# A change to a kernel

A Trainium2 kernel in raw Bass. Each change is traced through the code before it is run; then its result is given, and at the end why.

## The inputs

The reference program's inputs, by name, type and shape:

~~~text
x: float32 [1250, 512]
src: int32 [20000]
dst: int32 [20000]
edge_attr_4: float32 [20000, 4]
edge_attr_8: float32 [20000, 8]
L0_gnn_Wq: float32 [512, 512]
L0_gnn_Wk: float32 [512, 512]
L0_gnn_Wv: float32 [512, 512]
L0_gnn_Wo: float32 [512, 512]
L0_gnn_ln1_g: float32 [512]
L0_gnn_ln1_b: float32 [512]
L0_gnn_ln2_g: float32 [512]
L0_gnn_ln2_b: float32 [512]
L0_gnn_W1: float32 [512, 256]
L0_gnn_b1: float32 [256]
L0_gnn_W2: float32 [256, 512]
L0_gnn_b2: float32 [512]
L0_ffn_gate_w: float32 [8, 512]
L0_ffn_gate_b: float32 [8]
L0_ffn_w1: float32 [8, 512, 2048]
L0_ffn_b1: float32 [8, 2048]
L0_ffn_w2: float32 [8, 2048, 512]
L0_ffn_b2: float32 [8, 512]
L1_gnn_W_up0: float32 [128, 128]
L1_gnn_W_up1: float32 [128, 128]
L1_gnn_W_mlp1: float32 [8, 64]
L1_gnn_W_mlp2: float32 [64, 64]
L1_gnn_W_mlp3: float32 [64, 64]
L1_gnn_W_mlp4: float32 [64, 512]
L1_gnn_W_out0: float32 [256, 128]
L1_gnn_W_out1: float32 [256, 128]
L1_ffn_Wr_sp: float32 [512, 8]
L1_ffn_br_sp: float32 [8]
L1_ffn_Wr_fq: float32 [512, 8]
L1_ffn_br_fq: float32 [8]
L1_ffn_Ws1: float32 [512, 256]
L1_ffn_bs1: float32 [256]
L1_ffn_Ws2: float32 [256, 512]
L1_ffn_bs2: float32 [512]
L1_ffn_W1_sp: float32 [8, 512, 256]
L1_ffn_b1_sp: float32 [8, 256]
L1_ffn_W2_sp: float32 [8, 256, 512]
L1_ffn_b2_sp: float32 [8, 512]
L1_ffn_W1_fq: float32 [8, 512, 256]
L1_ffn_b1_fq: float32 [8, 256]
L1_ffn_W2_fq: float32 [8, 256, 512]
L1_ffn_b2_fq: float32 [8, 512]
~~~

## The kernel

This version passes the check below. Parts that the changes do not touch are left out, as marked.

~~~python
import math
from contextlib import ExitStack
import concourse.bass as bass
from concourse import mybir
F32 = mybir.dt.float32
F16 = mybir.dt.float16
F32R = mybir.dt.float32r
I32 = mybir.dt.int32
U32 = mybir.dt.uint32
ALU = mybir.AluOpType
ACT = mybir.ActivationFunctionType
X_AXIS = mybir.AxisListType.X
NODES, DIM, EDGES = 1250, 512, 20000
P = 125
# ... lines 15 to 21 stand in the diff
ECOLS = EMAIN + 1
FILLS = 4
BATCH = 16
GROUP = LANES * EPP
GROUPS = (EDGES + BLOCKS * (GROUP - 1)) // GROUP
GROUPS += GROUPS % 2
ETILES = GROUPS * EPP
SLOTS = ETILES * LANES
QUADS = -(-GROUPS // 4)
# ... lines 31 to 45 left out
TT1 = (NODES + EXPERTS * (LANES - 1)) // LANES
TT1 += TT1 % 2
ROWS1 = TT1 * LANES
# ... lines 49 to 51 left out
class Chain:
    def __init__(self, engine, done):
        self.engine, self.done, self.n = engine, done, 0
    def __call__(self, instruction):
        instruction.then_inc(self.done, 1)
        self.n += 1
        self.engine.wait_ge(self.done, self.n)
def gnn_moe_gnn_moe(nc, I, out):
# ... lines 60 to 91 left out
    with top:
        sb = tile_in(top)
        X = sb("X", [P, TILES, DIM])
        FT = sb("FT", [128, KC, NODES])
        ident = sb("ident", [128, 128])
        ones = sb("ones", [128, 128])
        before = sb("before", [128, 128])
        earlier = sb("earlier", [128, 128])
# ... lines 100 to 109 stand in the diff
                w_in = sems_in(st)("wq_in", "wk_in", "wv_in")
                consts, blanked, fill_ready, filled = sems_in(st)("consts_ready", "tails_blank", "fill_ready", "rec_filled")
                routed, rows_ready, totals, recs_ready, pos_ready = sems_in(st)(
                    "routed", "rows_ready", "totals_ready", "recs_ready", "positions_ready")
                scattered = sems_in(st)("recs_scattered0", "recs_scattered1")
                stats_done, root_done, applied, turned, turned_moved = sems_in(st)(
                    "ln_stats", "ln_root", "ln_applied", "x_turned", "turned_moved")
# ... lines 117 to 119 left out
                srcI, dstI = sb("srcI", [LANES, ECOLS], I32), sb("dstI", [LANES, ECOLS], I32)
                a4, a8 = sb("a4", [LANES, ECOLS, 4]), sb("a8", [LANES, ECOLS, 8])
                pos, recs = sb("pos", [LANES, ECOLS], I32), sb("recs", [LANES, ECOLS, REC])
                dstF, dst16, posF = sb("dstF", [LANES, ECOLS]), sb("dst16", [LANES, ECOLS], F16), sb("posF", [LANES, ECOLS])
                slotI, tileI = sb("slotI", [LANES, ECOLS], I32), sb("tileI", [LANES, ECOLS], I32)
                ge, oh, cum, again = (sb("ge", [LANES, BLOCKS + 1, ECOLS], F16), sb("oh", [LANES, BLOCKS, ECOLS], F16),
                                      sb("cum", [LANES, BLOCKS, ECOLS], F16), sb("again", [LANES, BLOCKS, ECOLS], F16))
# ... lines 127 to 132 stand in the diff
                EDGE_PARTS = [(0, 24), (24, 72), (72, ECOLS)]
                stats, mv = sb("stats", [P, TILES, 6]), sb("mv", [P, TILES, 2])
                root, rstd = sb("root", [P, TILES]), sb("rstd", [P, TILES])
                HT, QT = FT, sb("QT", [128, 2, NODES])
                W = [sb(f"Wqkv{i}", [128, KC, DIM]) for i in range(3)]
                ps = pb("ps", [128, 8, 512])
                TOTALS = (6, 7)
# ... lines 140 to 142 left out
                def main_part(ap):
                    return ap[0:EMAIN * LANES].rearrange("(p c) -> p c", p=LANES)
                def main_rows(ap):
                    return ap[0:EMAIN * LANES, :].rearrange("(p c) f -> p c f", p=LANES)
                with nc.Block() as block:
                    @block.sync
                    def _(sp):
                        sp.dma_start(dstI[:, 0:EMAIN], main_part(I["dst"])).then_inc(dst_in, 16)
                        sp.wait_ge(blanked, 1)
                        sp.dma_start(dstI[0:ETAIL, EMAIN:], I["dst"][EMAIN * LANES:].rearrange("(p c) -> p c", c=1)).then_inc(dst_in, 16)
                        sp.dma_start(srcI[:, 0:EMAIN], main_part(I["src"])).then_inc(src_in, 16)
                        sp.dma_start(srcI[0:ETAIL, EMAIN:], I["src"][EMAIN * LANES:].rearrange("(p c) -> p c", c=1)).then_inc(src_in, 16)
                        sp.wait_ge(fill_ready, 1)
                        whole = rec_dram.rearrange("(p c) w -> p c w", p=LANES)
# ... lines 157 to 159 left out
                        for tile, name in ((a4, "edge_attr_4"), (a8, "edge_attr_8")):
                            sp.dma_start(tile[:, 0:EMAIN, :], main_rows(I[name])).then_inc(attr_in, 16)
                            sp.dma_start(tile[0:ETAIL, EMAIN, :], I[name][EMAIN * LANES:, :]).then_inc(attr_in, 16)
# ... lines 163 to 174 left out
                    def _(pool):
                        nc.gpsimd.memset(srcI[:, EMAIN:], 0)
                        nc.gpsimd.memset(dstI[:, EMAIN:], -1)
                        nc.gpsimd.memset(a4[:, EMAIN, :], 0.0)
                        nc.gpsimd.memset(a8[:, EMAIN, :], 0.0).then_inc(blanked, 1)
                        nc.gpsimd.memset(ident[:], 0.0)
                        nc.gpsimd.memset(before[:], 0.0)
# ... lines 182 to 187 stand in the diff
                        pool.wait_ge(consts, 1)
                        nc.gpsimd.affine_select(out=before[:], in_=before[:], compare_op=ALU.is_ge, fill=1.0,
                                                base=0, pattern=[[-1, 128]], channel_multiplier=1)
                        nc.gpsimd.affine_select(out=ident[:], in_=ident[:], compare_op=ALU.not_equal, fill=1.0,
                                                base=0, pattern=[[-1, 128]], channel_multiplier=1)
                        nc.gpsimd.affine_select(out=earlier[:], in_=earlier[:], compare_op=ALU.is_ge, fill=1.0,
                                                base=0, pattern=[[1, 128]], channel_multiplier=-1).then_inc(consts, 1)
                        pool.wait_ge(filled, 16 * FILLS)
                        pool.wait_ge(recs_ready, 5)
                        for c in range(ECOLS):
# ... lines 198 to 200 left out
                            rows_of = LANES if c < EMAIN else ETAIL
                            batch = c // BATCH
                            if c % BATCH == 0 and batch >= 2:
                                pool.wait_ge(scattered[batch % 2], 16 * BATCH * (batch // 2))
# ... lines 205 to 207 left out
                        for b in range(2):
                            mine = sum(1 for c in range(ECOLS) if c // BATCH % 2 == b)
                            pool.wait_ge(scattered[b], 16 * mine)
                    @block.vector
                    def _(dve):
# ... lines 213 to 215 left out
                        nc.vector.memset(ge[:, BLOCKS, :], 0.0)
# ... lines 217 to 223 left out
                        for b in range(BLOCKS):
                            last = nc.vector.tensor_scalar(ge[:, b, :], dst16[:], float(P * (b // 2) + HALFB * (b % 2)), None, ALU.is_ge)
                        step(last)
                        step(nc.vector.tensor_tensor(oh[:], ge[:, 0:BLOCKS, :], ge[:, 1:BLOCKS + 1, :], ALU.subtract))
# ... lines 228 to 233 left out
                        step(nc.vector.tensor_scalar(gI[:], ps[:, TOTALS[1], 0:BLOCKS], float(GROUP - 1), None, ALU.add))
# ... lines 235 to 237 left out
                        step(nc.vector.tensor_tensor_scan(start[:], ones[:, 0:BLOCKS], grp[:], 0.0, ALU.mult, ALU.add))
                        step(nc.vector.tensor_tensor(start[:], start[:], grp[:], ALU.subtract))
                        step(nc.vector.scalar_tensor_tensor(out=base[:], in0=start[:], scalar=float(GROUP),
                                                            in1=ps[:, TOTALS[0], 0:BLOCKS], op0=ALU.mult, op1=ALU.add))
                        for c0, c1 in EDGE_PARTS:
                            mine, wide = slice(c0, c1), [LANES, BLOCKS, c1 - c0]
                            step(nc.vector.tensor_tensor(tmp[:, :, mine], cum[:, :, mine], base[:].unsqueeze(2).to_broadcast(wide), ALU.add))
# ... lines 245 to 247 left out
                            step(nc.vector.tensor_scalar(tileI[:, mine], slotI[:, mine], int(math.log2(LANES)), None, ALU.arith_shift_right))
                            step(nc.vector.tensor_scalar(slotI[:, mine], slotI[:, mine], LANES - 1, None, ALU.bitwise_and))
# ... lines 250 to 253 left out
                        for t in range(TILES):
                            last = nc.vector.bn_stats(stats[:, t, :], X[:, t, :])
                        step(last)
                        for t in range(TILES):
                            last = nc.vector.bn_aggr(mv[:, t, :], stats[:, t, :])
                        last.then_inc(stats_done, 1)
                        dve.wait_ge(root_done, 1)
                        step(nc.vector.reciprocal(rstd[:], root[:]))
# ... lines 262 to 268 stand in the diff
                                step(nc.vector.scalar_tensor_tensor(out=sums[:], in0=every, scalar=start[:, b:b + 1], in1=sums[:],
                                                                    op0=ALU.is_ge, op1=ALU.add))
                        nc.vector.memset(blockI[:, 0:1], 0)
                        step(nc.vector.tensor_tensor(blockI[:, 1:], odd[:], even[:], ALU.add))
                        step(nc.vector.tensor_scalar(turnI[:, 1:], blockI[:, 1:], 1.0, None, ALU.add))
                        step(nc.vector.memset(region4[:], 0))
                        step(nc.vector.tensor_scalar(region4[:, 0:GROUPS], blockI[:, 1:], REGIONS - 1, None, ALU.bitwise_and))
                        in_quad = region4[:].rearrange("p (q k) -> p q k", k=4)
                        step(nc.vector.tensor_copy(quadI[:], in_quad[:, :, 3]))
                        for k in (2, 1, 0):
                            step(nc.vector.scalar_tensor_tensor(out=quadI[:], in0=quadI[:], scalar=float(REGIONS), in1=in_quad[:, :, k],
                                                                op0=ALU.mult, op1=ALU.add))
                        step(nc.vector.tensor_scalar(even[:], even[:], float(P - HALFB), None, ALU.mult))
                        step(nc.vector.scalar_tensor_tensor(out=low[:], in0=odd[:], scalar=float(HALFB), in1=even[:],
                                                            op0=ALU.mult, op1=ALU.add))
                        step(nc.vector.tensor_tensor(grp[:], start[:], grp[:], ALU.add))
                        step(nc.vector.tensor_scalar(endI[:], grp[:], float(EPP), float(CRING), ALU.mult, ALU.add))
                        for m in range(KC * len(CHUNKS)):
# ... lines 287 to 289 left out
                            for half in range(2):
                                mine, others = slice(DK * half, DK * (half + 1)), slice(DK * (1 - half), DK * (2 - half))
                                last = nc.vector.tensor_tensor(KT[others, 2 * j + half, c0:c0 + cn], ps[mine, n % 8, 0:cn],
                                                               KT[mine, 2 * j + half, c0:c0 + cn].bitcast(F32), ALU.subtract)
                            last.then_inc(moved, 1)
                    @block.tensor
                    def _(pe):
                        pe.wait_ge(consts, 2)
                        pe.wait_ge(rows_ready, 1)
                        nc.tensor.matmul(ps[:, TOTALS[0], 0:BLOCKS], before[:], rows[:], start=True, stop=True)
                        nc.tensor.matmul(ps[:, TOTALS[1], 0:BLOCKS], ones[:], rows[:], start=True, stop=True).then_inc(totals, 1)
# ... lines 301 to 325 left out
                    def _(act):
# ... lines 327 to 336 left out
                        for n, (which, j, c0, cn) in enumerate(jobs):
# ... lines 338 to 343 left out
                            elif which == 1:
                                for half in range(2):
                                    mine = slice(DK * half, DK * (half + 1))
                                    nc.scalar.activation(KT[mine, 2 * j + half, c0:c0 + cn], ps[mine, n % 8, 0:cn], ACT.Copy
                                                         ).then_inc(upper_moved, 1)
                            else:
                                nc.scalar.activation(V[:, j, :], ps[:P, n % 8, :], ACT.Copy).then_inc(v_moved, 1)
# ... lines 351 to 424 left out
        def query_tiles(stack):
# ... lines 426 to 430 left out
            def stage(sp, i):
                if not isinstance(i, int) or i > 0:
# ... lines 433 to 436 left out
            def split(pool, i, par):
                pool.wait_ge(q_loaded, 32 * (i + 1))
                if not isinstance(i, int):
                    pool.wait_ge(tiles_scored, i - 1)
                    pool.sem_inc(tick, 1)
                nc.gpsimd.tensor_copy(QS[par][:, 0, :, 0:P], QF[:]).then_inc(upper_ready, 1)
                pool.wait_ge(upper_ready, 2 * i + 1)
                nc.gpsimd.tensor_tensor(QS[par][:, 1, :, 0:P], QF[:], QS[par][:, 0, :, 0:P].bitcast(F32),
                                        ALU.subtract).then_inc(upper_ready, 1)
# ... lines 446 to 452 stand in the diff
            with ExitStack() as st:
                sb, pb = tile_in(st), bank_in(st)
                RECS = sb("recs_in", [128, ETILES, REC])
                loaded, numbered, cleared, steps, hot, counted, logged, evicted, zeroed, tick = sems_in(st)(
                    "recs_loaded", "nodes_numbered", "cleared", "steps", "one_hots_ready", "counted", "logged",
                    "evicted", "zeroed", "tick")
                (granted,) = sems_in(st)("region_granted")
                nodes16 = sb("nodes16", [128, HALFN], F16)
                srcI, parityI = sb("srcI", [128, ETILES], I32), sb("parityI", [128, ETILES], I32)
                halfS, local, key16 = sb("halfS", [128, ETILES]), sb("local", [128, ETILES]), sb("key16", [128, GROUPS, EPP], F16)
# ... lines 463 to 465 left out
                def groups(engine, body):
                    with engine.Fori(0, GROUPS // AHEAD) as r:
                        for k in range(AHEAD):
                            body(AHEAD * r + k, k)
                    for g in range(GROUPS // AHEAD * AHEAD, GROUPS):
                        body(g, g % AHEAD)
                with nc.Block() as block:
                    @block.sync
                    def _(sp):
                        sp.dma_start(RECS[:], rec_dram.rearrange("(p c) w -> p c w", p=128)).then_inc(loaded, 16)
                        stage(sp, 0)
# ... lines 477 to 481 left out
                    def _(pool):
                        nc.gpsimd.memset(least[:], 2.0 ** -60)
                        nc.gpsimd.iota(nodes16[:], pattern=[[1, HALFN]], base=0, channel_multiplier=0,
                                       allow_small_or_imprecise_dtypes=True).then_inc(numbered, 1)
                        def grant(g, k):
                            turn = pool.value_load(turnI[0:1, bass.ds(g + 1, 1)], min_val=1, max_val=BLOCKS)
# ... lines 488 to 490 left out
                        split(pool, 0, 0)
                    @block.vector
                    def _(dve):
# ... lines 494 to 496 left out
                        nc.vector.tensor_tensor(local[:].rearrange("p (g t) -> p g t", t=EPP),
                                                RECS[:, :, 1].rearrange("p (g t) -> p g t", t=EPP),
                                                low[:].unsqueeze(2).to_broadcast([128, GROUPS, EPP]), ALU.subtract)
# ... lines 500 to 506 left out
                        def one_hots(g, k):
                            n = EPP * g
                            dve.wait_ge(granted, g + 1)
                            dve.sem_inc(tick, 1)
                            dve.wait_ge(counted, n + EPP)
                            nc.vector.tensor_tensor(ohD[:, EPP * k:EPP * (k + 1), :],
                                                    nodes16[:, 0:2 * HALFB].unsqueeze(1).to_broadcast([128, EPP, 2 * HALFB]),
                                                    key16[:, bass.ds(g, 1), :].rearrange("p a t -> p (a t)")
                                                    .unsqueeze(2).to_broadcast([128, EPP, 2 * HALFB]), ALU.is_equal)
                            for t in range(EPP):
                                last = nc.vector.tensor_scalar(ohS[:, EPP * k + t, :], nodes16[:], halfS[:, bass.ds(n + t, 1)],
                                                               None, ALU.is_equal)
                            last.then_inc(hot, 1)
                        groups(dve, one_hots)
                    @block.tensor
# ... lines 522 to 547 stand in the diff
                        act.sem_inc(evicted, REGIONS)
                        for b in range(BLOCKS):
                            i, half = b // 2, b % 2
                            rows = HALFB if half == 0 else P - HALFB
                            first = REGION * (b % REGIONS)
                            if b < BLOCKS - 1:
                                end = act.value_load(endI[0:1, b:b + 1], min_val=CRING, max_val=ETILES + CRING)
# ... lines 555 to 557 left out
                            for odd in range(2):
                                nc.scalar.activation(LA[HALFB * half:HALFB * half + rows, i, odd:NODES:2],
                                                     ps[HALFB * odd:HALFB * odd + rows, first:first + HALFN], ACT.Ln,
                                                     bias=least[HALFB * odd:HALFB * odd + rows, :], scale=4.0).then_inc(logged, 1)
                            if b + REGIONS < BLOCKS:
# ... lines 563 to 565 left out
        def attend(KT, V, LA, T, QS, tiles_scored, q_split, stage, split):
            with ExitStack() as st:
# ... lines 568 to 572 left out
                S = sb("S", [P, 2, NODES])
# ... lines 574 to 587 left out
                with nc.Block() as block:
                    @block.sync
                    def _(sp):
                        stage(sp, 1)
                        with sp.Fori(1, TILES // 2) as r:
                            for par in range(2):
                                stage(sp, 2 * r + par)
                    @block.gpsimd
                    def _(pool):
                        split(pool, 1, 1)
                        with pool.Fori(1, TILES // 2) as r:
                            for par in range(2):
                                split(pool, 2 * r + par, par)
                    @block.tensor
                    def _(pe):
                        def scores(par, h, pairs):
                            if h == 0:
                                pe.wait_ge(q_split[par], pairs)
                            for c0, cn in CHUNKS:
                                for part in range(2):
                                    last = nc.tensor.matmul(score_ps[:P, c0:c0 + cn], QS[par][:, part, h, 0:P],
                                                            KT[:, h, c0:c0 + cn], start=part == 0, stop=part == 1)
# ... lines 610 to 619 left out
                        def values(par, q, part):
                            for s in range(TILES // 2 * part, TILES // 2 * (part + 1)):
                                for half in range(2):
                                    last = nc.tensor.matmul(out_ps[DK * half:DK * (half + 1), par, P * q:P * (q + 1)],
                                                            V[:, s, DK * (2 * q + half):DK * (2 * q + half + 1)],
# ... lines 625 to 628 left out
                        def spread_inverse(par, tiles):
                            pe.wait_ge(inverse, 3 * tiles)
# ... lines 631 to 661 left out
                        with pe.Fori(1, TILES // 2 - 1) as r:
# ... lines 663 to 669 left out
                    def _(dve):
                        def deepen(i):
                            nc.vector.scalar_tensor_tensor(out=LA[:, i, :], in0=LA[:, i, :], scalar=2.5e28, in1=LA[:, i, :],
                                                           op0=ALU.mult, op1=ALU.min).then_inc(deepened, 1)
                        def mask(n, par, h, pairs):
# ... lines 675 to 678 left out
                            nc.vector.tensor_tensor_reduce(
                                out=S[:, h % 2, :], in0=score_ps[:P, 0:NODES], in1=LA[:, 2 * pairs - 2 + par, :],
# ... lines 681 to 727 left out
                    def _(act):
# ... lines 729 to 757 left out
                        with act.Fori(1, TILES // 2 - 1) as r:
# ... lines 759 to 1045 left out
        def edge_layers(stack, inputs, banks):
# ... lines 1047 to 1054 left out
            def where(step):
                r, rest = divmod(step, 8)
                stage, x = divmod(rest, 2)
                batch = 2 * r + x
                cols = 64 * min(8, ETILES - 8 * batch)
                return r, stage, x, batch, cols
            def on_pe(pe, step):
                r, stage, x, batch, cols = where(step)
# ... lines 1063 to 1066 left out
                if 4 * r + stage > 0:
                    pe.wait_ge(out[x], 4 * r + stage)
                if stage == 0:
                    tiles = cols // 64
                    last = nc.tensor.transpose(banks[x][0:REC * tiles, 0:128],
                                               RECS[:, 8 * batch:8 * batch + tiles, :].rearrange("p t w -> p (t w)"), ident[:])
                elif stage == 1:
# ... lines 1074 to 1077 left out
                else:
                    src = (h1, h2)[stage - 2]
                    last = nc.tensor.matmul(banks[x][:, 0:cols], W[stage - 1][:], src[:, x, 0:cols], start=True, stop=True)
                last.then_inc(done[x], 1)
            def on_act(act, step):
                r, stage, x, batch, cols = where(step)
                if batch >= ECHUNKS:
                    return
                act.wait_ge(done[x], 4 * r + stage + 1)
                if stage == 0:
                    used = REC * cols // 64
                    nc.scalar.activation(fT[0:used, x, :], banks[x][0:used, 0:128], ACT.Copy).then_inc(out[x], 1)
                else:
                    if stage == 3 and batch >= 4:
                        act.wait_ge(stored[batch % 4], 16 * (batch // 4))
                    dst = (h1[:, x, 0:cols], h2[:, x, 0:cols], h3[:, batch % 4, 0:cols])[stage - 1]
                    nc.scalar.activation(dst, banks[x][:, 0:cols], ACT.Silu, scale=scales[stage - 1]).then_inc(out[x], 1)
# ... lines 1095 to 1102 left out
        def place_choices(N, best, bestI, weight, slot_in, slot_out, sync_work, edges):
            with ExitStack() as st:
# ... lines 1105 to 1121 left out
                base, node, nodeF = (sb("base", [P, TILES, 2]), sb("node", [P, TILES, 2], I32),
# ... lines 1123 to 1130 left out
                with nc.Block() as block:
# ... lines 1132 to 1138 left out
                    def _(pool):
# ... lines 1140 to 1144 left out
                        nc.gpsimd.iota(node[:], pattern=[[P, TILES], [NODES, 2]], base=EXPERTS * ROWS0,
                                       channel_multiplier=1).then_inc(numbered, 1)
                        pool.wait_ge(bases_ready, 1)
                        for t in range(TILES):
# ... lines 1149 to 1153 left out
                            step(nc.gpsimd.tensor_tensor(mine, mine, base[:, t, :], ALU.add))
# ... lines 1155 to 1163 left out
                    def _(dve):
# ... lines 1165 to 1168 left out
                        e8 = count[:P, 0:EXPERTS].unsqueeze(1).to_broadcast(wide)
# ... lines 1170 to 1184 left out
                        step(nc.vector.scalar_tensor_tensor(out=base[:], in0=idxF[:], scalar=float(ROWS0), in1=nodeF[:],
# ... lines 1186 to 1301 left out
        def experts0(first):
            with ExitStack() as st:
# ... lines 1304 to 1323 left out
                with nc.Block() as block:
# ... lines 1325 to 1335 left out
                    def _(sp):
# ... lines 1337 to 1340 left out
                        with sp.Fori(0, EXPERTS // 2 - 1) as r:
# ... lines 1342 to 1357 left out
                    def _(pool):
# ... lines 1359 to 1365 left out
                        with pool.Fori(0, EXPERTS // 2 - 1) as r:
# ... lines 1367 to 1370 left out
                    def _(pe):
# ... lines 1372 to 1377 left out
                        def turn(r, b):
                            e = 2 * r + b
                            pe.wait_ge(x_loaded[b], 32 * (r + 1))
                            for c in range(2):
                                if not (isinstance(r, int) and e == 0):
# ... lines 1383 to 1424 left out
                        with pe.Fori(1, PAIRS - 1) as r:
# ... lines 1426 to 1431 left out
                    def _(act):
# ... lines 1433 to 1448 left out
                        with act.Fori(0, EXPERTS - 1) as e:
# ... lines 1450 to 1453 left out
                    def _(dve):
                        dve.sem_inc(y_free, 2)
                        dve.wait_ge(b_ready, 2)
                        with dve.Fori(0, EXPERTS // 2) as r:
# ... lines 1458 to 1467 left out
        def send_rows(stack, picks):
# ... lines 1469 to 1500 left out
            def all_stored(engine):
                engine.wait_ge(stored, 32 * TILES)
# ... lines 1503 to 1561 left out
                        nc.vector.bn_aggr(mv[:, t, :], st6[:, t, :]).then_inc(stats_done, 1)
                        between(t)
                        dve.wait_ge(root_done, t + 1)
                        step(nc.vector.reciprocal(rstd[:, t:t + 1], root[:, t:t + 1]))
                        nc.vector.scalar_tensor_tensor(out=shift[:, t:t + 1], in0=mv[:, t, 0:1], scalar=-1.0,
                                                       in1=rstd[:, t:t + 1], op0=ALU.mult, op1=ALU.mult).then_inc(scaled, 1)
            return load, first_added, store, fetch, all_stored, on_pe, on_act, on_dve
# ... lines 1569 to 1574 stand in the diff
                RECS = sb("RECS", [128, ETILES, REC])
                (recs_loaded,) = sems_in(st)("recs_loaded")
                arrived = sems_in(st)(*[f"rows_arrived{t}" for t in range(BATCH)])
                h3_in = sems_in(st)("hidden_in0", "hidden_in1")
                (w_loaded, w_scaled, cleared, local, weighed, products, summed, taken, idx_ready, numbered, one_hots, weighted,
                 tick) = sems_in(st)(
                    "w4_loaded", "w4_scaled", "sums_cleared", "locals_ready", "edge_weights_done", "products_ready", "tile_summed",
# ... lines 1582 to 1584 left out
                srcI = sb("srcI", [128, ETILES], I32)
                local_dst = sb("local_dst", [128, GROUPS + BATCH // EPP, EPP])
                idx = sb("idx", [128, 2, BATCH], I32)
                rows = sb("rows", [128, BATCH, DIM])
                lane = sb("lane", [128, HALFB])
                oh, ohy = sb("oh", [128, 2, BATCH, HALFB]), sb("ohy", [128, OHY, 4, HALFB])
                prod = sb("prod", [128, 2, 8, MUL])
# ... lines 1592 to 1604 stand in the diff
                        load_mix(sp)
                        first_added(sp)
                        sp.dma_start(RECS[:], rec_dram.rearrange("(p c) w -> p c w", p=128)).then_inc(recs_loaded, 16)
                        for half in range(2):
                            sp.dma_start(W4[EHID * half:EHID * (half + 1), :], I["L1_gnn_W_mlp4"]).then_inc(w_loaded, 16)
                        for c in range(ECHUNKS):
                            if c == 2:
                                store_rows(sp)
                            if c >= 2:
                                sp.wait_ge(weighed, BATCH // 2 * (c - 1))
                            cols = 64 * min(BATCH, ETILES - BATCH * c)
                            sp.dma_start(h3[:, c % 2, 0:cols], h3_dram[:, 512 * c:512 * c + cols]).then_inc(h3_in[c % 2], 16)
                    @block.gpsimd
                    def _(pool):
                        nc.gpsimd.iota(lane[:], pattern=[[1, HALFB]], base=0, channel_multiplier=0,
                                       allow_small_or_imprecise_dtypes=True).then_inc(numbered, 1)
                        pool.sem_inc(products, BATCH)
# ... lines 1622 to 1624 left out
                        def gather(g, par, tiles):
                            nc.gpsimd.tensor_copy(idx[:, par, 0:tiles], srcI[:, bass.ds(BATCH * g, tiles)]).then_inc(idx_ready, 1)
                            pool.wait_ge(idx_ready, g + 2)
                            pool.sem_inc(tick, 1)
                            for t in range(tiles):
                                pool.wait_ge(products, BATCH * g + t + 1)
# ... lines 1631 to 1637 left out
                    def _(pe):
                        def weigh(g, par, pair):
                            if pair == 0:
                                pe.wait_ge(h3_in[par], 16 * (g // 2 + 1) if isinstance(g, int) else 8 * g + 16 - 8 * par)
                            pe.wait_ge(products, BATCH * g + 2 * pair + BATCH - 2)
# ... lines 1643 to 1647 left out
                        def sum_tile(t):
                            first, last_of = t % EPP == 0, t % EPP == EPP - 1
                            bank, ohs, pr = t // EPP % 2, ohy[:, t % OHY], prod[:, t % 2]
# ... lines 1651 to 1663 left out
                        pe.wait_ge(w_loaded, 32)
                        pe.wait_ge(w_scaled, 2)
                        weigh(0, 0, 0)
                        def work(g, par, tiles):
                            for t in range(tiles):
                                n = BATCH * g + t
                                if t % 2 == 0:
# ... lines 1671 to 1677 stand in the diff
                                if t % EPP == 0:
                                    pe.wait_ge(taken, BATCH // EPP * g + t // EPP + 1)
                                sum_tile(t)
                        rounds(pe, work)
                    @block.scalar
                    def _(act):
                        def work(g, par, tiles):
                            act.wait_ge(one_hots, g + 1)
                            act.sem_inc(tick, 1)
                            for t in range(tiles):
                                act.wait_ge(summed, BATCH * g + t + 1 + BATCH - OHY)
                                act.sem_inc(tick, 1)
                                for i in range(4):
                                    last = nc.scalar.activation(ohy[:, t % OHY, i, :], oh[:, par, t, :], ACT.Copy,
                                                                scale=RECS[:, bass.ds(BATCH * g + t, 1), 4 + i])
# ... lines 1693 to 1697 left out
                    def _(dve):
                        def take_sums(g1, bank):
                            block = dve.value_load(blockI[0:1, bass.ds(g1, 1)], min_val=0, max_val=BLOCKS - 1)
                            dve.wait_ge(summed, EPP * g1 + BATCH)
                            dve.wait_ge(taken, g1 + 1)
                            sums = MSG[:, bass.ds(block, 1), :].rearrange("p a n -> p (a n)")
                            nc.vector.tensor_tensor(sums, sums, acc[:, bank, :], ALU.add).then_inc(taken, 1)
                        def mark(batch, par, tiles):
                            wide = [128, tiles, HALFB]
                            dst = local_dst[:, bass.ds(BATCH // EPP * batch, tiles // EPP), :].rearrange("p g t -> p (g t)")
                            nc.vector.tensor_tensor(oh[:, par, 0:tiles], lane[:].unsqueeze(1).to_broadcast(wide),
                                                    dst.unsqueeze(2).to_broadcast(wide), ALU.is_equal).then_inc(one_hots, 1)
# ... lines 1710 to 1712 left out
                        def between(t):
                            if t < (BLOCKS - FIRST) // CLEAR:
                                nc.vector.memset(MSG[:, FIRST + CLEAR * t:FIRST + CLEAR * (t + 1), :], 0.0).then_inc(cleared, 1)
                            elif t == BLOCKS // CLEAR - 1:
                                dve.wait_ge(recs_loaded, 16)
                                nc.vector.tensor_copy(srcI[:], RECS[:, :, 0]).then_inc(idx_ready, 1)
                                nc.vector.memset(local_dst[:, GROUPS:, :], -1.0)
                                nc.vector.tensor_tensor(local_dst[:, 0:GROUPS], RECS[:, :, 1].rearrange("p (g t) -> p g t", t=EPP),
                                                        low[:].unsqueeze(2).to_broadcast([128, GROUPS, EPP]), ALU.subtract
                                                        ).then_inc(local, 1)
                            elif t == BLOCKS // CLEAR:
# ... lines 1724 to 1728 left out
                            elif t == BLOCKS // CLEAR + 1:
                                dve.wait_ge(numbered, 1)
                                dve.wait_ge(local, 1)
                                mark(0, 0, BATCH)
                        mix_on_dve(dve, between)
                        dve.wait_ge(cleared, (BLOCKS - FIRST) // CLEAR)
                        dve.sem_inc(summed, BATCH)
                        dve.sem_inc(weighted, BATCH)
                        dve.sem_inc(taken, 1)
                        def work(g, par, tiles):
                            for t in range(tiles):
                                n = BATCH * g + t
                                dve.wait_ge(summed, n + BATCH - 1)
                                dve.wait_ge(weighed, BATCH // 2 * g + t // 2 + 1)
                                dve.wait_ge(arrived[t], 16 * (g + 1))
                                pr = prod[:, t % 2, :, :]
                                w = w_ps[:, t % 4, :].rearrange("p (b c) -> p b c", c=MUL)
                                s = rows[:, t, :].rearrange("p (b c) -> p b c", c=MUL)
                                nc.vector.tensor_tensor(pr[:, 0:2, :], w[:, 0:2, :], s[:, 0:1, :].to_broadcast([128, 2, MUL]), ALU.mult)
                                nc.vector.tensor_tensor(pr[:, 2:8, :].rearrange("p (a m) c -> p a m c", a=2),
# ... lines 1749 to 1760 stand in the diff
                        take_sums(GROUPS, (GROUPS - 1) % 2)
        def tail(MSG, N, top_of, slots, expertI, load_bank, load_biases):
            BOTH = 2 * EXPERTS
            parts = ((0, 4), (4, 8), (8, TILES))
            wide = [P, 2 * TILES, EXPERTS]
            with ExitStack() as st:
                sb, pb = tile_in(st), bank_in(st)
# ... lines 1768 to 1789 left out
                grp, gI, start = sb("grp", [P, BOTH]), sb("gI", [P, BOTH], I32), sb("start", [P, BOTH])
# ... lines 1791 to 1798 left out
                with nc.Block() as block:
# ... lines 1800 to 1815 left out
                    def _(pool):
# ... lines 1817 to 1821 left out
                        nc.gpsimd.iota(rev[:], pattern=[[-1, EXPERTS]], base=EXPERTS, channel_multiplier=0,
                                       allow_small_or_imprecise_dtypes=True).then_inc(reversed_ready, 1)
# ... lines 1824 to 1978 left out
                    def _(dve):
# ... lines 1980 to 2029 left out
                        step(nc.vector.tensor_scalar(gI[:], cum[:, :, TILES - 1], float(LANES - 1), None, ALU.add))
                        step(nc.vector.tensor_scalar(gI[:], gI[:], int(math.log2(LANES)), None, ALU.arith_shift_right))
# ... lines 2032 to 2034 left out
                        step(nc.vector.tensor_scalar(grp[:], start[:], float(LANES), None, ALU.mult))
# ... lines 2036 to 2041 left out
                        for b in range(2):
                            tile_wide = [P, TT1, EXPERTS - 1]
                            last = nc.vector.tensor_tensor(
                                at_least[:, b], count[:P, 0:TT1].unsqueeze(2).to_broadcast(tile_wide),
# ... lines 2046 to 2085 left out
        def experts1(expertI, first, space, N_rows, slots_of_second, biases, picks, result):
# ... lines 2087 to 2090 left out
            with ExitStack() as st:
                sb, pb = tile_in(st), bank_in(st)
                UP = EXPERTS * KC * FF1
                spare = BLOCKS * DIM - UP
# ... lines 2095 to 2115 left out
                with nc.Block() as block:
                    def expert_of(engine, n):
                        return engine.value_load(expertI[0:1, n:n + 1], min_val=0, max_val=EXPERTS - 1)
                    @block.sync
                    def _(sp):
                        def rows_of(n):
# ... lines 2122 to 2125 left out
                            rows = slice((n % TT1) * LANES, (n % TT1 + 1) * LANES)
# ... lines 2127 to 2152 left out
                    def _(pool):
# ... lines 2154 to 2157 left out
                        for n in range(N):
                            rows = slice((n % TT1) * LANES, (n % TT1 + 1) * LANES)
# ... lines 2160 to 2271 left out
                                    dve.wait_ge(arrived[t % 2], 16 * (t // 2 + 1))
                                    add(0, t, got[:P, t % 2, :])
                        dve.wait_ge(added, TILES)
                        for t in range(TILES):
                            dve.wait_ge(last_in[t % RING], 16 * (t // RING + 1))
                            add(1, t, xe[t % RING][:P, :])
        whole_x = I["x"].rearrange("(t p) d -> p t d", p=P)
# ... lines 2279 to 2288 stand in the diff
            best, bestI = sb1("best", [P, TILES, 8]), sb1("bestI", [P, TILES, 8], U32)
            weight = sb1("weight", [P, TILES, 2])
            slot_in, slot_out = sb1("slot_in", [P, TILES, 2], I32), sb1("slot_out", [128, TILES, 2], I32)
            with ExitStack() as first:
                weights_of_first, load_first_weights = first_weights(first)
                with ExitStack() as routing:
                    sb2 = tile_in(routing)
# ... lines 2296 to 2301 left out
            MSG = sb1("MSG", [128, BLOCKS, DIM])
            messages(MSG, [(yout0, lambda t, c=c: slot_out[:, t, c:c + 1], lambda t, c=c: weight[:, t, c:c + 1]) for c in range(2)])
            with ExitStack() as ffn:
                sb2 = tile_in(ffn)
                first_bank, load_first_bank = bank_weights(ffn, BANKS[0])
                top_of, slots = sb2("top_of", [P, 2 * TILES]), sb2("slots", [128, 2 * TILES], I32)
                expertI = sb2("expertI", [P, 2 * TT1], I32)
# ... lines 2309 to 2335 left out
~~~

## The check

Each version is built for the chip and then run in the instruction-level simulator with its race detector on. The run must end, and the outputs must be finite and agree with the reference within bounds. A version can fail by a data race, a semaphore race, a deadlock, NaN or inf, wrong values, a read of memory that it has not written, or a refusal by the build. The simulator fills memory that was never written with NaN and refuses most reads of bytes that still belong to an earlier tile. The race detector takes semaphore waits and drains, with what follows from them, as order. Queue order serves between TensorE's matmuls and transposes, except in the row-tile case below; on another engine it does not order a compute instruction's write after an earlier compute instruction's read, whatever the distance. It also counts as data races, when nothing orders them, two engines on one PSUM bank and 32-partition quadrant, reads included; two matmuls from different row tiles of one tiling mode into one bank and quadrant; and two Pool instructions in which different Q7 cores both read or both write the same 16 partitions, the cores being counted from each operand's start partition. A wait on an engine's compute instruction covers its earlier compute instructions. Most reads of SBUF or PSUM bytes last written under another tensor's name are refused, padding included.

## Change 1, to the kernel above

~~~diff
--- before.py
+++ after.py
@@ -15,7 +15,7 @@
 TILES = NODES // P
 KC = DIM // 128
 HEADS, DK = 8, 64
-LANES, EPP = 128, 2
+LANES, EPP = 128, 1
 HALFB, BLOCKS, REGIONS, REGION, CRING = 64, 2 * TILES, 4, 1024, 8
 EMAIN = EDGES // LANES
 ETAIL = EDGES - EMAIN * LANES
@@ -100,10 +100,9 @@
         zeros = sb("zeros", [128, DIM])
         count = sb("count", [128, 128])
         tiny = sb("tiny", [128, 1])
-        blockI, turnI = (sb(n, [128, GROUPS + 1], I32) for n in ("blockI", "turnI"))
-        quadI = sb("quadI", [128, QUADS], I32)
-        endI, low = sb("endI", [128, BLOCKS], I32), sb("low", [128, GROUPS])
-        def front(KT, V):
+        blockI = sb("blockI", [128, GROUPS + 1], I32)
+        low = sb("low", [128, GROUPS])
+        def front(KT, V, turnI, quadI, endI):
             with ExitStack() as st:
                 sb, pb = tile_in(st), bank_in(st)
                 dst_in, src_in, attr_in, x_in = sems_in(st)("dst_in", "src_in", "attr_in", "x_in")
@@ -127,6 +126,7 @@
                 tmp = sb("tmp", [LANES, BLOCKS, ECOLS])
                 rows, base, grp = sb("rows", [LANES, BLOCKS]), sb("base", [LANES, BLOCKS]), sb("grp", [LANES, BLOCKS])
                 gI, start = sb("gI", [LANES, BLOCKS], I32), sb("start", [LANES, BLOCKS])
+                numbers = sb("numbers", [LANES, GROUPS])
                 odd, even = sb("odd", [LANES, GROUPS]), sb("even", [LANES, GROUPS])
                 region4 = sb("region4", [LANES, 4 * QUADS], I32)
                 fill = sb("fill", [LANES, ETILES // FILLS, REC])
@@ -182,6 +182,8 @@
                         nc.gpsimd.memset(earlier[:], 0.0)
                         nc.gpsimd.memset(ones[:], 1.0)
                         nc.gpsimd.memset(tiny[:], EPS)
+                        nc.gpsimd.iota(numbers[:], pattern=[[1, GROUPS]], base=0, channel_multiplier=0,
+                                       allow_small_or_imprecise_dtypes=True)
                         nc.gpsimd.iota(count[:], pattern=[[1, 128]], base=0, channel_multiplier=0,
                                        allow_small_or_imprecise_dtypes=True)
                         nc.gpsimd.memset(zeros[:], 0.0).then_inc(consts, 1)
@@ -262,7 +264,7 @@
                         for t in range(TILES):
                             nc.vector.tensor_scalar(X[:, t, :], X[:, t, :], mv[:, t, 0:1], rstd[:, t:t + 1],
                                                     ALU.subtract, ALU.mult).then_inc(applied, 1)
-                        every = count[:, 0:GROUPS]
+                        every = numbers[:]
                         for sums, first in ((odd, 1), (even, 2)):
                             step(nc.vector.tensor_scalar(sums[:], every, start[:, first:first + 1], None, ALU.is_ge))
                             for b in range(first + 2, BLOCKS, 2):
@@ -446,7 +448,7 @@
                 pool.wait_ge(upper_ready, 2 * i + 2)
                 pool.sem_inc(q_split[par], 1)
             return QS, tiles_scored, q_split, stage, split
-        def count_edges(LA, stage, split):
+        def count_edges(LA, stage, split, turnI, quadI, endI):
             HALFN = NODES // 2
             PARTS = [(0, 512), (512, HALFN - 512)]
             AHEAD = CRING // EPP
@@ -522,26 +524,27 @@
                     def _(pe):
                         pe.wait_ge(cleared, 1)
                         pe.sem_inc(counted, CRING)
-                        def sums(g, k, regions):
+                        def sums(g, k, slot0, regions):
                             region = ((regions >> (2 * k)) & (REGIONS - 1)) * REGION
                             pe.wait_ge(hot, g + 1)
                             pe.sem_inc(tick, 1)
                             for t in range(EPP):
-                                slot = EPP * k + t
+                                slot = EPP * slot0 + t
                                 for c0, cn in PARTS:
                                     last = nc.tensor.matmul(ps[:, bass.ds(region + c0, cn)], ohD[:, slot, :],
                                                             ohS[:, slot, c0:c0 + cn], start=False, stop=False, skip_group_check=True)
                             last.then_inc(counted, EPP)
                         def regions_of(quad):
                             return pe.value_load(quadI[0:1, bass.ds(quad, 1)], min_val=0, max_val=REGIONS ** 4 - 1)
-                        with pe.Fori(0, GROUPS // 4) as r:
-                            regions = regions_of(r)
-                            for k in range(4):
-                                sums(4 * r + k, k, regions)
-                        if GROUPS % 4:
-                            regions = regions_of(GROUPS // 4)
-                            for k in range(GROUPS % 4):
-                                sums(GROUPS // 4 * 4 + k, k, regions)
+                        with pe.Fori(0, GROUPS // AHEAD) as r:
+                            for quad in range(AHEAD // 4):
+                                regions = regions_of(AHEAD // 4 * r + quad)
+                                for k in range(4):
+                                    sums(AHEAD * r + 4 * quad + k, k, 4 * quad + k, regions)
+                        for g in range(GROUPS // AHEAD * AHEAD, GROUPS):
+                            if g % 4 == 0:
+                                regions = regions_of(g // 4)
+                            sums(g, g % 4, g % AHEAD, regions)
                     @block.scalar
                     def _(act):
                         act.wait_ge(numbered, 1)
@@ -1569,6 +1572,8 @@
         def messages(MSG, picks):
             BATCH = 8
             FULL, REST = ETILES // BATCH, ETILES % BATCH
+            SIZES = [BATCH] * FULL + [REST] * (REST > 0)
+            LOOPS = (len(SIZES) - 1) // 2
             OHY = 4
             with ExitStack() as st:
                 sb, pb = tile_in(st), bank_in(st)
@@ -1592,13 +1597,15 @@
                 acc, w_ps = pb("acc", [128, 2, 512]), pb("w_ps", [128, 4, 512])
                 load_mix, first_added, store_rows, fetch_rows, rows_stored, mix_on_pe, mix_on_act, mix_on_dve = send_rows(st, picks)
                 def rounds(engine, body):
-                    with engine.Fori(0, FULL // 2) as r:
+                    with engine.Fori(0, LOOPS) as r:
                         for par in range(2):
                             body(2 * r + par, par, BATCH)
-                    for g in range(FULL // 2 * 2, FULL):
-                        body(g, g % 2, BATCH)
-                    if REST:
-                        body(FULL, FULL % 2, REST)
+                    for g in range(2 * LOOPS, len(SIZES)):
+                        body(g, g % 2, SIZES[g])
+                def next_size(g):
+                    if not isinstance(g, int):
+                        return BATCH
+                    return SIZES[g + 1] if g + 1 < len(SIZES) else 0
                 with nc.Block() as block:
                     @block.sync
                     def _(sp):
@@ -1671,7 +1678,7 @@
                                     pair = t // 2 + 1
                                     if pair < tiles // 2:
                                         weigh(g, par, pair)
-                                    elif tiles == BATCH:
+                                    elif next_size(g):
                                         weigh(g + 1, 1 - par, 0)
                                 pe.wait_ge(products, n + 1 + BATCH)
                                 pe.wait_ge(weighted, n + 1 + BATCH)
@@ -1749,12 +1756,9 @@
                                                         w[:, 2:4, :].unsqueeze(2).to_broadcast([128, 2, 3, MUL]),
                                                         s[:, 1:4, :].unsqueeze(1).to_broadcast([128, 2, 3, MUL]), ALU.mult
                                                         ).then_inc(products, 1)
-                                if t == 0 and tiles == BATCH:
+                                if t == 0 and next_size(g):
                                     dve.wait_ge(weighted, BATCH * g + BATCH)
-                                    if isinstance(g, int) and g + 1 == FULL:
-                                        mark(g + 1, 1 - par, REST)
-                                    else:
-                                        mark(g + 1, 1 - par, BATCH)
+                                    mark(g + 1, 1 - par, next_size(g))
                                 if t % EPP == EPP - 1:
                                     take_sums(BATCH // EPP * g + t // EPP, (t // EPP + 1) % 2)
                         rounds(dve, work)
@@ -2279,10 +2283,12 @@
         with ExitStack() as attention:
             sb1 = tile_in(attention)
             KT, V = sb1("KT", [128, HEADS, NODES], F32R), sb1("V", [P, TILES, DIM])
-            front(KT, V)
+            turnI, quadI = sb1("turnI", [128, GROUPS + 1], I32), sb1("quadI", [128, QUADS], I32)
+            endI = sb1("endI", [128, BLOCKS], I32)
+            front(KT, V, turnI, quadI, endI)
             LA = sb1("LA", [P, TILES, NODES])
             QS, tiles_scored, q_split, stage, split = query_tiles(attention)
-            count_edges(LA, stage, split)
+            count_edges(LA, stage, split, turnI, quadI, endI)
             attend(KT, V, LA, FT, QS, tiles_scored, q_split, stage, split)
         with ExitStack() as moe:
             sb1 = tile_in(moe)
~~~

### Trace

1. Hunks in order.
 - `EPP` 2 to 1. GROUP becomes 128. GROUPS = (20000+20·127)//128 = 176, already even. ETILES 196→176, SLOTS 22528, QUADS 44, ring depth `AHEAD` 4→8.
 - `turnI`, `quadI`, `endI` leave the top scope and become parameters of `front`.
 - New tile `numbers` [128,176], filled by a Pool `iota`, replaces `count[:, 0:GROUPS]` as `every`.
 - `count_edges` takes the three tiles. Its TensorE loop runs by 8 groups, with `slot0` for the ring slot.
 - `messages` gains `SIZES`, `LOOPS`, `next_size`; `rounds`, `weigh` look-ahead and `mark` use them.
 - The attention scope allocates the three tiles.

2. `numbers`. The old `count` has 128 columns, and 176 groups would overrun it, so a wider tile is needed. Who writes it before DVE reads it? The Pool `iota` precedes `nc.gpsimd.memset(zeros[:], 0.0).then_inc(consts, 1)`, and a wait on that covers it. TensorE does `pe.wait_ge(consts, 2)` before the `totals` matmuls. DVE's `start` comes from the PSUM totals, whose wait stands in left-out lines, and `every` is read only with `start`. The second `consts` increment also follows Pool's wait for the first. The values 0..175 are exact in fp32. The iota covers 128 partitions from partition 0, so each Q7 core writes its own 16. Closed as far as the printed chain goes.

3. Moved tiles. `turnI`, `quadI`, `endI` are written in `front` (`turnI[:, 1:]`, `quadI[:]`, `endI[:]`) and read in `count_edges` under the same handles. They belong to `attention`, which outlives both. Is an unwritten byte read? `grant` reads `turnI[0:1, bass.ds(g + 1, 1)]`, indices 1..176 of 177, all written. `quadI` indices are 0..43 of 44. `region4` has 176 = 4·44 columns, all written. `blockI` and `low`, needed in `messages`, stay at the top. No printed later line uses the moved names.

4. Space. Top per-partition bytes were 792+100+80+392 = 1364 and are now 708+704 = 1412. Attention holds 708+176+80 = 964 more. `front` adds 704 for `numbers` and about 930 for `odd`, `even`, `region4`, while `fill` loses 5·REC words. `RECS` tiles shrink by 20·REC words. Growth is about 1 KiB in attention and near 2 KiB in `front`; the total cannot be formed from the printed lines.

5. Counting ring. `one_hots` at group g uses slot k = g%8 and waits `counted` ≥ n+EPP = g+1. `counted` starts at CRING = 8 and rises one per group. For g=8 the wait is 9, so group 0 has been consumed; for g=175 it is 176, group 167 consumed, the same slot 7. Does TensorE read the same slot? `AHEAD * r + 4 * quad + k` has slot0 = 4·quad+k. At r=0, quad=1, k=2: g=6, slot 6. At r=21, quad=1, k=3: g=175, slot 7, quad index 2·21+1 = 43. The region shift uses k within the quad, matching `in_quad`. 176//8 = 22 exactly, so the remainder loops are empty and unbound `regions` never occurs.

6. Eviction. `endI` = cumulative groups·1 + 8, matching `counted`; its maximum 184 equals `ETILES + CRING`. `turnI` = block+1 against `evicted` started at 4: block 4 would need 5, one eviction, if the omitted lines of `grant` wait on it as named. Could the deeper ring deadlock? DVE can be 8 groups ahead, but needs `granted`; TensorE consumes in the same order, and an eviction needs only earlier groups. No cycle appears.

7. Message rounds. FULL=22, REST=0, SIZES has 22 entries, LOOPS = 21//2 = 10. The loop gives g=0..19, then static 20 and 21. `next_size(20)`=8 and `next_size(21)`=0, so the last batch neither marks nor weighs batch 22. Without this, the old `tiles == BATCH` would have waited for a nonexistent batch. `weigh(20,0,0)` from symbolic g=19 waits 8·20+16 = 176 on `h3_in[0]`; even chunks 0..20 make 11 loads, 176. `weigh(21,1,0)` waits 16·(10+1) = 176; odd chunks 1..21 make 11 loads. This takes `ECHUNKS` as 22; its defining line is left out.

8. One group per tile: can TensorE overwrite an `acc` bank being read? `sum_tile` uses bank t%2 and TensorE waits `taken` ≥ 8g+t+1 = n+1. `taken` starts at 1, and `take_sums(j)` makes it j+2. So tile n waits for `take_sums(n-1)`, which read group n-2, the same bank. For n=0 the wait is 1, met at once after the increment. For n=175 it is 176, `take_sums(174)` done. DVE's `take_sums(n)` waits `summed` ≥ n+8, tile n-1 finished, and reads bank (t+1)%2 = (n-1)%2. TensorE may then write only bank n%2. The Trainium skill's PSUM page makes simultaneous access to one bank and quadrant an error; these two waits keep the banks apart.

9. Is there a cycle? At tile n DVE waits `summed` ≥ n+7 (tile n-2), publishes products, then waits for tile n-1. TensorE's tile n-1 needs products through n-1, already published, `taken` ≥ n, already reached by `take_sums(n-2)`, and `weighted`. ACT weighting tile n-1 needs only tile n-5 summed and its batch's mark. A `weigh` at even t waits for products through tile t-1, published. DVE's own `weighed` pair for n was issued at TensorE tile n-2 or n-3, before those sums. At t=0 the mark's wait `weighted` ≥ 8g+8 needs tiles through 8g-1 weighted, hence tile 8g-5 summed: progress. The chain always points backward.

10. First and last takes. `take_sums(0,1)` reads bank 1 with block 0; the initial clearing of `acc` lies in left-out lines, and is the same bank as before. The last is `take_sums(176, 1)`, group 175 in bank 175%2 = 1, `blockI` index 176 of 177, `summed` 184 = 8+176. `MSG` additions are serialised by `dve.wait_ge(taken, g1 + 1)`. With t%1 = 0 `first` and `last_of` hold on every tile, so each tile is its own accumulation group; the matmul flags are left out.

11. Shapes. `local_dst` is [128,184,1]; `mark(21,1,8)` reads columns 168..175, all written from records. `key16[:, ds(g,1), :]` flattens to [128,1] and broadcasts to [128,1,128], the shape of one `ohD` slot. `one_hots` totals 22 marks, matching ACT's last wait g+1 = 22. `fill` is 176//4 = 44 columns, exact. Edge batches all hold 8 tiles, 512 columns.

12. Forecast. No fault follows from the printed lines. The riskiest access is DVE's per-tile read of `acc` beside TensorE's next tile; `pe.wait_ge(taken, BATCH // EPP * g + t // EPP + 1)` closes it. What remains is space in attention and the omitted matmul, group-rounding and edge-layer lines. A pass is expected.

Verdict before the run: it passes the check (chance of passing: 80 in 100).

### Result

The version passed the check.

## Why change 1 passed

A near version failed with a data race:

~~~text
RaceCondition: Single-core race (core 0)
WRITE(ohD) without proper synchronization with prior op READ(ohD) which is PE instruction #188, but this WRITE is only synchronized with PE instructions through #180.
Prior Instruction I-1601 :  PE Matmult out=[dt.float32@ps_2_set:R[PE_tmp_1599][[4096, 128], [1, 113]]] in=[dt.float16@ohS_set+512:[[5000, 128], [1, 113]], dt.float16@ohD_set:[[1024, 128], [1, 128]]] start_tensor_calc=False stop_tensor_calc=False tile_size=(128, 128) tile_position=(0, 0)  update:S[counted]++1
[cut]
~~~

From that version to this one (the hunks that bear on the fault; 4 others are left out):

~~~diff
--- before.py
+++ after.py
@@ -525,10 +525,10 @@
                         pe.wait_ge(cleared, 1)
                         pe.sem_inc(counted, CRING)
-                        def sums(g, k, regions):
+                        def sums(g, k, slot0, regions):
                             region = ((regions >> (2 * k)) & (REGIONS - 1)) * REGION
                             pe.wait_ge(hot, g + 1)
                             pe.sem_inc(tick, 1)
                             for t in range(EPP):
-                                slot = EPP * k + t
+                                slot = EPP * slot0 + t
                                 for c0, cn in PARTS:
                                     last = nc.tensor.matmul(ps[:, bass.ds(region + c0, cn)], ohD[:, slot, :],
@@ -537,12 +537,13 @@
                         def regions_of(quad):
                             return pe.value_load(quadI[0:1, bass.ds(quad, 1)], min_val=0, max_val=REGIONS ** 4 - 1)
-                        with pe.Fori(0, GROUPS // 4) as r:
-                            regions = regions_of(r)
-                            for k in range(4):
-                                sums(4 * r + k, k, regions)
-                        if GROUPS % 4:
-                            regions = regions_of(GROUPS // 4)
-                            for k in range(GROUPS % 4):
-                                sums(GROUPS // 4 * 4 + k, k, regions)
+                        with pe.Fori(0, GROUPS // AHEAD) as r:
+                            for quad in range(AHEAD // 4):
+                                regions = regions_of(AHEAD // 4 * r + quad)
+                                for k in range(4):
+                                    sums(AHEAD * r + 4 * quad + k, k, 4 * quad + k, regions)
+                        for g in range(GROUPS // AHEAD * AHEAD, GROUPS):
+                            if g % 4 == 0:
+                                regions = regions_of(g // 4)
+                            sums(g, g % 4, g % AHEAD, regions)
                     @block.scalar
                     def _(act):
~~~

With `EPP` at 1, `AHEAD = CRING // EPP` grows from 4 to 8, so DVE's `one_hots` writes ring slot g%8, while the quad decoding still comes in fours. The place most easily broken is TensorE's slot index. The passing text reads `slot = EPP * slot0 + t`, with `slot0` given as `4 * quad + k` (or `g % AHEAD`), which is g%8; the region shift keeps k = g%4.

The near version used `slot = EPP * k + t` with k = g%4, so group 4 read slot 0, group 8's slot. DVE's wait `dve.wait_ge(counted, n + EPP)` frees only the group eight back: before writing slot 0 for group 8 it needs `counted` 9, that is group 0 finished. Group 4's read of slot 0 is four groups later. The message fits: the WRITE of `ohD` is ordered through PE instruction #180, but the READ is #188. The instruction named reads `ohD_set` without an offset and `ohS_set+512`, likely slot 0 and the second part of `PARTS`, and its region matmul updates `counted`.

The deciding rule comes from code and message: the reader must use the slot that the ring wait protects. In the passing version the same wait, with matching slots, covers it.

On a chip. No chip run of this version is shown, and a pass in the simulator leaves that open.

The trace in hindsight. Step 5 decided it: it ran g=6 and g=175 and matched TensorE's slot to DVE's under the `counted` wait. Step 9 is false where it says "DVE's own `weighed` pair for n was issued at TensorE tile n-2 or n-3": `pair = t // 2 + 1` at even t issues tile n's pair at tile n-2 for even n and n-3 for odd n, but tiles 0 and 1 get theirs from `weigh(0, 0, 0)` before the loop. The forecast does not depend on it.

The pass settles the doubts left open: space in step 4, the `grant` and eviction lines in step 6, `ECHUNKS` in step 7, and the `acc` clearing and matmul flags in step 10. Steps 2, 4, 6, 7 and 10 rested partly on left-out lines.

To carry over. When a change alters a ring's depth, recompute the slot index on both the writing and the reading engine and check that the freeing wait names the same slot, especially where another index, such as the quad position, used to coincide with it.
